# A change to a kernel

A Trainium2 kernel in raw Bass. Each change is traced through the code before it is run; then its result is given, and at the end why.

## The inputs

From the reference program:

~~~python
kernel_name = 'mk_prb_d2_jaxref_r8_09b2d6'
~~~

The reference program's inputs, by name, type and shape:

~~~text
L0_attn_x: float32 [8, 512, 128]
L0_attn_norm_w: float32 [128]
L0_attn_Wq: float32 [128, 128]
L0_attn_Wk: float32 [128, 128]
L0_attn_Wv: float32 [128, 128]
L0_attn_Wqf: float32 [8, 16]
L0_attn_Wkf: float32 [8, 16]
L0_attn_Wout: float32 [256, 128]
L0_ffn_w1_w: float32 [512, 128]
L0_ffn_w1_s: float32 [512]
L0_ffn_w2_w: float32 [512, 128]
L0_ffn_w2_s: float32 [512]
L0_ffn_h1_w: float32 [512, 512]
L0_ffn_h1_s: float32 [512]
L0_ffn_h2_w: float32 [512, 512]
L0_ffn_h2_s: float32 [512]
L0_ffn_w3_w: float32 [128, 512]
L0_ffn_w3_s: float32 [128]
L1_attn_Wq: float32 [128, 128]
L1_attn_bq: float32 [128]
L1_attn_Wk: float32 [128, 128]
L1_attn_bk: float32 [128]
L1_attn_Wv: float32 [128, 128]
L1_attn_bv: float32 [128]
L1_attn_Wo: float32 [128, 128]
L1_attn_bo: float32 [128]
L1_attn_ln_gamma: float32 [128]
L1_attn_ln_beta: float32 [128]
L1_ffn_Wg: float32 [8, 128]
L1_ffn_W1: float32 [8, 128, 512]
L1_ffn_b1: float32 [8, 512]
L1_ffn_W2: float32 [8, 512, 128]
L1_ffn_b2: float32 [8, 128]
~~~

## The kernel

This version passes the check below. Parts that the changes do not touch are left out, as marked.

~~~python
from contextlib import ExitStack
import math
import concourse.bass as bass
from concourse import mybir
F32 = mybir.dt.float32
F32R = mybir.dt.float32r
BF16 = mybir.dt.bfloat16
I32 = mybir.dt.int32
U32 = mybir.dt.uint32
ALU = mybir.AluOpType
ACT = mybir.ActivationFunctionType
AX_X = mybir.AxisListType.X
P = 128
NB, T = 8, 512
FIRST, LAST = 0, NB - 1
NT = T // P
H, D = 16, 8
G, HG = 4, 4
ROWS = 32
FC = 4
E = 8
WIN = 64
WQ = P + WIN
LIN, CAUSAL, SLIDE = range(3)
# ... lines 25 to 28 left out
TRI_AT = {0: 0, 1: 512, 3: 896, 2: 1024}
TRI_N = {j: T - P * j for j in range(NT)}
PROBS = 1280
SLIDE_AT = {j: WQ * j for j in range(NT)}
SLIDE_N = {j: min(WQ, T - P * j) for j in range(NT)}
SLOTS = 4
LOW = 2 * NT * WQ
SENT, PLACED = 3 * 16, HG * 16
SETUP_LOADS, FIRST_LOADS, GATE_LOADS, HIDDEN_LOADS, LATER_LOADS, EXPERT_LOADS = 5, 4, 6, 2, 17, 2
ROUTING = 6
K2 = 2
ROW = P + 2
STRIDE = NB * T + P
TILES = NB * T // P + E - 1
AFTER = E * STRIDE
REGION = AFTER + P * E
NOWHERE = 1 << 16
XB, OB, WB = 8, 4, 4
FULL = -(-((NB - 1) * T - E * (P - 1)) // P)
REST = TILES - FULL
READY = K2 * FULL
# ... lines 50 to 54 left out
PAIRS = G * GROUP
LIN_UNITS, CMAX_UNITS, CAUSAL_UNITS = tri_units("lin"), tri_units("cmax"), tri_units("causal")
SMAX_UNITS, SLIDE_UNITS = slide_units("smax"), slide_units("slide")
HALF = PAIRS // 2
# ... lines 59 to 68 left out
def turned_by(d):
# ... lines 70 to 75 stand in the diff
def pairs_order(before):
    units, a = [], 0
# ... lines 78 to 84 left out
    for d, (kind, n) in enumerate(maxima(before)):
# ... lines 86 to 97 left out
def slide_order(before, this, after):
    units = []
    for n in range(len(SLIDE_UNITS)):
# ... lines 101 to 103 left out
        units += ["q1", "k1"] if n == 8 and after else []
# ... lines 105 to 111 stand in the diff
def dense_order(this, after):
    units = ["h1_0"] if after else []
# ... lines 114 to 125 left out
MIXED, QUERIED, ROUTED, AT_MAXIMA = 2, 3, 8, 37
# ... lines 127 to 130 left out
    units = ["prefix"]
# ... lines 132 to 152 left out
    for unit in units:
# ... lines 154 to 169 left out
SHAPES = {
# ... lines 171 to 180 left out
def build(nc, dram, out):
    with ExitStack() as ctx:
        def sb(name, shape, dt=F32, where=ctx):
            return where.enter_context(nc.sbuf_tensor(name, shape, dt))
        def pb(name, shape=(P, 512)):
            return ctx.enter_context(nc.psum_tensor(name, list(shape), F32))
        wq, wk, wv, wqm = (sb(n, [P, P]) for n in ("wq_s", "wk_s", "wv_s", "wqm_s"))
# ... lines 188 to 194 stand in the diff
        wgT = sb("wgT_s", [P, E])
# ... lines 196 to 201 left out
        table = sb("table", [P, 1])
# ... lines 203 to 210 stand in the diff
        ot = sb("ot", [P, 2, T])
# ... lines 212 to 222 left out
        rows, pad_row = sb("rows", [P, NT, K2, ROW]), sb("pad_row", [P, ROW])
# ... lines 224 to 227 left out
        with ExitStack() as early:
            Q1, QM, K1 = sb("Q1", [P, G, T], F32R, early), sb("QM", [P, G, T], F32R, early), sb("K1", [P, H, T], F32R, early)
# ... lines 230 to 246 stand in the diff
        wqfT, wkfT = (probs[0:16, 1, P * n:P * (n + 1)] for n in range(2))
# ... lines 248 to 253 stand in the diff
            "cleared": 0, "halves_set": 0, "slots_set": 0, "slots2_set": 0, "keys1_cleared": 0, "keys2_cleared": 0, "setup_pe": 0, "setup_dve": 0, "setup_done": 0,
# ... lines 255 to 260 left out
            "masked0": H // 2, "masked1": H // 2, "masked2": H // 2, "slide_edge": H // 2, "slide_middle": H // 2,
# ... lines 262 to 268 stand in the diff
            counts[f"tile_loaded{n}"] = 0
# ... lines 270 to 273 left out
        S = {name: ctx.enter_context(nc.semaphore(name)) for name in counts}
        def due(name, sequence, count):
            (b, ahead), each = sequence, counts[name]
            return b * each + (ahead * each + count)
# ... lines 278 to 285 left out
        def full_sem(run, unit):
            return S[f"full{PLACE[run[0]][unit][0]}"]
        def taken_sem(run, unit):
            return S[f"taken{PLACE[run[0]][unit][0]}"]
        def full_at(run, unit):
            return in_bank(run, unit) + 1
        def taken_at(run, unit):
            return in_bank(run, unit) + 1
        def bank_of(run, unit):
            return bank[PLACE[run[0]][unit][0]]
# ... lines 296 to 308 left out
        slots_to = {"q1": Q1, "qm1": QM, "k1": K1, "q2": Q2, "k2": K2b}
        @block.sync
        def _(sp):
# ... lines 312 to 333 left out
            for dst, src in later_loads:
                sp.dma_start(dst, src).then_inc(S["later_weights"], 16)
# ... lines 336 to 360 stand in the diff
                send(name, halves[0], (0, 2) if name in ("k1", "k2") else (0, 1))
                sp.wait_ge(taken_sem(run, name), taken_at(run, name))
                send(name, halves[1], (1,) if name in ("k1", "k2") else (2,))
            def fetch_sent(sequence, name):
                sp.wait_ge(S[f"sent_{name}"], due(f"sent_{name}", sequence, SENT))
                fetch(name)
# ... lines 367 to 384 left out
            def body(run, before, this, after):
# ... lines 386 to 389 left out
                    place_max(run, "slide_max", mrow_s, Q1, "placed_s")
# ... lines 391 to 397 stand in the diff
                if not after:
                    load_experts(run)
                    sp.wait_ge(S["lists_ready"], 1)
                    sp.wait_ge(S["rows_sent"], due("rows_sent", (b, 0), 0))
                    load_tiles(0, XB)
# ... lines 403 to 423 stand in the diff
                run, lag = ("tail", NB), XB - 3
                sp.wait_ge(S["pads_counted"], 1)
                sp.wait_ge(S["routing_set"], ROUTING)
# ... lines 427 to 453 left out
            def load_tiles(first, behind):
                for i in range(first, behind):
                    if i >= XB:
# ... lines 457 to 467 stand in the diff
            body(("last", LAST), *PARTS["last"])
# ... lines 469 to 473 left out
        def _(pe):
            def to_bank(run, unit):
                free = in_bank(run, unit)
                if not isinstance(free, int) or free > 0:
                    pe.wait_ge(taken_sem(run, unit), free)
                return bank_of(run, unit)
            def wait_taken(run, unit):
                pe.wait_ge(taken_sem(run, unit), taken_at(run, unit))
            def turn(run, unit, tile, rows=P):
                to = to_bank(run, unit)
                for t in range(NT):
                    mm = pe.transpose(to[0:rows, t * P:(t + 1) * P], tile(t), ident[:, :])
                mm.then_inc(full_sem(run, unit), 1)
            def project(run, unit, w, x):
                pe.matmul(to_bank(run, unit)[:, :], w, x, start=True, stop=True).then_inc(full_sem(run, unit), 1)
            def project_rows(run, unit, x, w, n=P):
                to = to_bank(run, unit)
                for t in range(NT):
                    mm = pe.matmul(to[:, t * n:(t + 1) * n], x[:, t * P:(t + 1) * P], w, start=True, stop=True)
                mm.then_inc(full_sem(run, unit), 1)
            def dense(run, unit, w, src, c, parts=range(FC)):
                to = bank_of(run, unit) if parts[0] else to_bank(run, unit)
# ... lines 496 to 501 stand in the diff
                for at, left, right in parts:
                    mm = pe.matmul(to[:, at:at + right.shape[1]], left, right, start=True, stop=True, skip_group_check=True)
                mm.then_inc(full_sem(run, unit), 1)
# ... lines 505 to 537 left out
            def weigh(sequence, kind, g, other=None):
                V = V2 if kind == CAUSAL else V1
                if kind == SLIDE:
                    pe.wait_ge(S["slide_middle"], due("slide_middle", sequence, 2 * g + 2))
                    pe.wait_ge(S["slide_edge"], due("slide_edge", sequence, 2 * g + 2))
                else:
                    pe.wait_ge(S[f"masked{kind}"], due(f"masked{kind}", sequence, 2 * g + 2))
                if g:
                    pe.wait_ge(S[f"heads_copied{kind}"], due(f"heads_copied{kind}", sequence, g))
                elif other:
                    pe.wait_ge(S[f"heads_copied{other[0]}"], due(f"heads_copied{other[0]}", other[1], G))
                starts, widths, head = (SLIDE_AT, SLIDE_N, NT * WQ) if kind == SLIDE else (TRI_AT, TRI_N, PROBS)
                for j in range(NT):
                    for i in range(HG):
                        at = head * (i % 2) + starts[j]
                        mm = pe.matmul(heads[ROWS * i:ROWS * i + D + 1, P * j:P * j + widths[j]],
                                       V[:, j, HG * g + i, :], slot_of(kind, 2 * g + i // 2)[:, at:at + widths[j]],
                                       start=(j == 0), stop=(j == NT - 1), skip_group_check=True)
                mm.then_inc(S[f"heads_out{kind}"], 1)
            def turn_heads(run, sequence, kind, g):
                pe.wait_ge(S[f"heads_copied{kind}"], due(f"heads_copied{kind}", sequence, g + 1))
                turn(run, f"rows{kind}_{g}", lambda t: ot[:, g % 2, t * P:(t + 1) * P])
            def turn_attn(run, kind):
                wait_taken(run, f"rows{kind}_{G - 1}")
                turn(run, f"cols{kind}", lambda t: attn[:, t, :])
# ... lines 563 to 581 left out
            def mix_first(run):
                for kind in (LIN, SLIDE):
                    wait_taken(run, f"cols{kind}")
                to = to_bank(run, "mixed_first")
                for t in range(NT):
                    for n, kind in enumerate((LIN, SLIDE)):
                        mm = pe.matmul(to[:, t * P:(t + 1) * P], attnT[:, kind, t * P:(t + 1) * P], wout[:, n, :], start=(n == 0), stop=(n == 1))
                mm.then_inc(full_sem(run, "mixed_first"), 1)
# ... lines 590 to 609 left out
            def pairs_stage(run, before):
# ... lines 611 to 618 left out
                def beside_causal(n):
# ... lines 620 to 631 left out
                    if before and n in CAUSAL_TURN:
                        turn_heads(run, previous, CAUSAL, CAUSAL_TURN[n])
# ... lines 634 to 639 stand in the diff
                    while a < scores_by(before, d):
# ... lines 641 to 648 left out
# ... lines 649 to 654 stand in the diff
                    if (kind, n) == ("cmax", 7):
# ... lines 656 to 661 left out
            def slide_stage(run, before, this, after):
# ... lines 663 to 666 left out
                for n in range(len(SLIDE_UNITS)):
# ... lines 668 to 688 left out
                    if n in SLIDE_WEIGH and this:
# ... lines 690 to 696 stand in the diff
                        for c in range(FC):
                            project(run, f"gate{c}", w1T[:, c * P:(c + 1) * P], xnT[:, :])
                            project(run, f"up{c}", w2T[:, c * P:(c + 1) * P], xnT[:, :])
                    if n == 18 and before:
# ... lines 701 to 766 stand in the diff
                begun = ROUTED
                for n in range(PAIRS):
                    if n == 0:
# ... lines 770 to 777 stand in the diff
                    if n == HALF:
# ... lines 779 to 825 left out
            def run_tiles(first, behind):
                for i in range(first, behind):
                    if i + 2 < K2 * TILES:
                        tile_turn(i + 2)
                    if i + 1 < K2 * TILES:
                        tile_in(i + 1)
                    tile_back(i)
# ... lines 833 to 835 left out
# ... lines 836 to 856 stand in the diff
            def evacuate(run, unit, to, func, scale=1.0, bias=0.0):
                act.wait_ge(full_sem(run, unit), full_at(run, unit))
                return act.activation(to, bank_of(run, unit)[:, :], func, scale=scale, bias=bias)
            def split_hi(run, sequence, name, bias=0.0):
                evacuate(run, name, parts_of[name][0], ACT.Identity, bias=bias).then_inc(S[f"hi_{name}"], 1)
# ... lines 862 to 883 left out
            def gelu(run, unit, to, scale):
                evacuate(run, unit, to, ACT.Gelu, scale=scale).then_inc(taken_sem(run, unit), 1)
# ... lines 886 to 916 left out
            def slide_stage(run, before, this, after):
# ... lines 918 to 920 left out
                for n in range(len(SLIDE_UNITS)):
# ... lines 922 to 926 left out
                    if n == 4 and after:
                        evacuate(run, "hT1", hT[:, :], ACT.Identity, scale=norm_w[:, 0:1]).then_inc(taken_sem(run, "hT1"), 1)
                    if n == 8 and after:
                        split_hi(run, nxt, "q1")
# ... lines 931 to 941 stand in the diff
                if after:
# ... lines 943 to 950 stand in the diff
                        gelu(run, f"h2_{c}", hidden_c[c], sh2[:, c:c + 1])
# ... lines 952 to 955 left out
                    evacuate(run, "hT2", hT[:, :], ACT.Identity, scale=gamma[:, 0:1], bias=beta[:, 0:1]).then_inc(taken_sem(run, "hT2"), 1)
# ... lines 957 to 968 left out
                    act.wait_ge(taken_sem(run, "q2"), taken_at(run, "q2"))
# ... lines 970 to 976 left out
                    act.wait_ge(taken_sem(run, "h2_3"), taken_at(run, "h2_3"))
# ... lines 978 to 984 left out
            def weigh_tile(i):
# ... lines 986 to 988 left out
                act.activation(tile_out[:, i % OB, :], tile_out_bank(i), ACT.Identity, scale=tile_rows[:, i % XB, P:P + 1]).then_inc(S["tile_weighed"], 1)
            def run_tiles(first, behind):
                for i in range(first, behind):
# ... lines 992 to 999 stand in the diff
            dense_stage(("opening", -1), False, True)
# ... lines 1001 to 1017 left out
        def _(pool):
# ... lines 1019 to 1060 left out
            def add_tile(i):
# ... lines 1062 to 1069 left out
                pool.indirect_dma_start(out=out.rearrange("b t d -> (b t) d"),
# ... lines 1071 to 1076 stand in the diff
                for p in range(H // 2):
# ... lines 1078 to 1080 left out
                for p in range(H // 2):
                    if p == 7 and after:
# ... lines 1083 to 1092 stand in the diff
                    pool.wait_ge(S["stored"], due("stored", now, 0))
                pool.tensor_tensor(y[:, :, :], x1[:, :, :], bo1[:, :].unsqueeze(1).to_broadcast([P, NT, P]), ALU.add)\
                    .then_inc(S["y_init"], 1)
# ... lines 1096 to 1101 stand in the diff
            def set_routing():
                pool.iota(counted[:, 0:NT], [[P, NT]], base=0, channel_multiplier=1).then_inc(S["routing_set"], 1)
                pool.wait_ge(S["routing_set"], 1)
                pool.tensor_copy(token[:, :], counted[:, 0:NT]).then_inc(S["routing_set"], 1)
# ... lines 1106 to 1111 left out
                pool.tensor_copy(base[:, :], counted[:, 0:K2 * E]).then_inc(S["routing_set"], 1)
# ... lines 1113 to 1133 left out
            pool.memset(euler[:, :, :], math.e)
# ... lines 1135 to 1145 stand in the diff
                body(("steady", b), *PARTS["steady"])
# ... lines 1147 to 1157 left out
        def _(dve):
# ... lines 1159 to 1247 left out
                dve.wait_ge(taken_sem(run, "logits"), taken_at(run, "logits"))
# ... lines 1249 to 1285 left out
                dve.tensor_copy(pad_at[:, :], base[:, :]).then_inc(S["pads_counted"], 1)
# ... lines 1287 to 1334 left out
                    dve.sem_inc(S["lists_ready"], 1)
# ... lines 1336 to 1356 left out
                    dve.sem_inc(S["lists_ready"], 1)
# ... lines 1358 to 1370 left out
            def add_mixed(run, sequence):
                dve.wait_ge(S["y_init"], due("y_init", sequence, 1))
# ... lines 1373 to 1383 stand in the diff
                _, b = run
# ... lines 1385 to 1424 left out
            def slide_stage(run, before, this, after):
# ... lines 1426 to 1429 left out
                for n in range(len(SLIDE_UNITS)):
# ... lines 1431 to 1445 left out
                    if n in (14, 22, 31) and this:
# ... lines 1447 to 1453 stand in the diff
                        add_mixed(run, previous)
# ... lines 1455 to 1459 left out
                    mask_middle(run, H // 2 - 1)
# ... lines 1461 to 1474 stand in the diff
                    dve.wait_ge(taken_sem(run, "mixed_first"), taken_at(run, "mixed_first"))
                    dve.sem_inc(S["x1_ready"], 1)
# ... lines 1477 to 1491 left out
                    dve.wait_ge(full_sem(run, "v2"), full_at(run, "v2"))
                    dve.tensor_tensor(V2[:, :, :, 0:D], bank_of(run, "v2")[:, :].rearrange("p (t h d) -> p t h d", t=NT, d=D),
                                      bv1[:, :].rearrange("p (h d) -> p h d", d=D).unsqueeze(1).to_broadcast([P, NT, H, D]), ALU.add)\
                        .then_inc(taken_sem(run, "v2"), 1)
# ... lines 1496 to 1533 left out
            def run_tiles(first, behind):
                for i in range(first + 2, min(behind + 2, K2 * TILES)):
                    stage_tile(i)
                    take_xT(i)
# ... lines 1538 to 1581 left out
        "wv": c(i["L0_attn_Wv"]), "wqfT": c(np.tile(np.transpose(i["L0_attn_Wqf"]), (1, H))),
# ... lines 1583 to 1602 left out
    dram = {name: nc.dram_tensor(f"in_{name}", shape, F32, kind="ExternalInput").ap() for name, shape in SHAPES.items()}
# ... lines 1604 to 1607 left out
~~~

## The check

Each version is built for the chip and then run in the instruction-level simulator with its race detector on. The run must end, and the outputs must be finite and agree with the reference within bounds. A version can fail by a data race, a semaphore race, a deadlock, NaN or inf, wrong values, a read of memory that it has not written, or a refusal by the build. The simulator fills memory that was never written with NaN and refuses most reads of bytes that still belong to an earlier tile. The race detector takes semaphore waits and drains, with what follows from them, as order. Queue order serves between TensorE's matmuls and transposes, except in the row-tile case below; on another engine it does not order a compute instruction's write after an earlier compute instruction's read, whatever the distance. It also counts as data races, when nothing orders them, two engines on one PSUM bank and 32-partition quadrant, reads included; two matmuls from different row tiles of one tiling mode into one bank and quadrant; and two Pool instructions in which different Q7 cores both read or both write the same 16 partitions, the cores being counted from each operand's start partition. A wait on an engine's compute instruction covers its earlier compute instructions. Most reads of SBUF or PSUM bytes last written under another tensor's name are refused, padding included.

## Change 1, to the kernel above

~~~diff
--- before.py
+++ after.py
@@ -70,6 +70,7 @@
     return {AHEAD + HALF + 2: 0, AHEAD + PAIRS + 2: 1}.get(d)
 LIN_WEIGH, LIN_TURN = {16: 0, 26: 1, 36: 2}, {23: 0, 33: 1}
 CAUSAL_WEIGH, CAUSAL_TURN = {16: 0, 26: 1, 36: 2}, {23: 0, 33: 1}
+GATES_AT = len(SLIDE_UNITS) // 2 - 1
 SLIDE_WEIGH, SLIDE_TURN = {12: 0, 20: 1, 30: 2}, {17: 0, 25: 1}
 def turned_at(before):
     return 31 if before else 0
@@ -105,7 +106,7 @@
         units += [f"rows{CAUSAL}_3"] if n == 10 and before else []
         units += ["qm1"] if n == 10 and after else []
         units += [f"cols{CAUSAL}"] if n == 13 and before else []
-        units += [f"{which}{c}" for c in range(FC) for which in ("gate", "up")] if n == 14 and after else []
+        units += [f"{which}{c}" for c in range(FC) for which in ("gate", "up")] if n == GATES_AT and after else []
         units += ["mixed_causal"] if n == 18 and before else []
         units += [f"rows{SLIDE}_{SLIDE_TURN[n]}"] if n in SLIDE_TURN and this else []
     return units
@@ -188,7 +189,10 @@
         wout = sb("wout_s", [P, 2, P])
         norm_w, gamma, beta, bq1, bk1 = (sb(n + "_s", [P, 1]) for n in ("norm_w", "gamma", "beta", "bq1", "bk1"))
         w1T, w2T = sb("w1T_s", [P, T]), sb("w2T_s", [P, T])
-        h1T, h2T, w3T = sb("h1T_s", [P, FC, T]), sb("h2T_s", [P, FC, T]), sb("w3T_s", [P, FC, P])
+        with ExitStack() as later:
+            h1T, h2T = sb("h1T_high", [P, FC, T], F32R, later), sb("h2T_high", [P, FC, T], F32R, later)
+        h1T_whole, h2T_whole = sb("h1T_s", [P, FC, T]), sb("h2T_s", [P, FC, T])
+        w3T = sb("w3T_s", [P, FC, P])
         s1, s2, sh1, sh2 = (sb(n + "_s", [P, FC]) for n in ("s1", "s2", "sh1", "sh2"))
         bv1, bo1 = (sb(n + "_s", [P, P]) for n in ("bv1", "bo1"))
         wq1, wk1, wv1, wo1 = (sb(n + "_s", [P, P]) for n in ("wq1", "wk1", "wv1", "wo1"))
@@ -203,8 +207,13 @@
         x_in, xa, xs, xn, hrow = (sb(n, [P, NT, P]) for n in ("x_in", "xa", "xs", "xn", "hrow"))
         xnT, hT = sb("xnT_s", [P, T]), sb("hT_s", [P, T])
         bn, mv, pw, rs = sb("bn", [P, NT, 6]), sb("mv", [P, NT, 2]), sb("pw", [P, 2, NT]), sb("rs", [P, 2, NT])
-        Q2, K2b = sb("Q2", [P, G, T], F32R), sb("K2", [P, H, T], F32R)
+        Q2 = sb("Q2", [P, G, T], F32R)
+        with ExitStack() as aside:
+            K2b = sb("K2", [P, H, T], F32R, aside)
+        whole_b = sb("whole_b", [P, H, T])[:, H // 2:H // 2 + FC, :]
         V1, V2 = sb("V1", [P, NT, H, D + 1]), sb("V2", [P, NT, H, D + 1])
+        with ExitStack() as aside:
+            high = sb("probs_high", [P, SLOTS, 2 * PROBS], F32R, aside)
         probs = sb("probs", [P, SLOTS, 2 * PROBS])
         mx_c, mx_s = sb("mx_c", [P, 2, H * NT // 2]), sb("mx_s", [P, P])
         mrow_c, mrow_s = [sb(f"mrow_c{n}", [H * NT // 2, P], F32R) for n in range(2)], sb("mrow_s", [H * NT, P], F32R)
@@ -230,17 +239,22 @@
         W1, W2 = sb("W1_s", [P, E, T]), sb("W2_s", [P, E, FC, P])
         w_in, w_out = sb("w_in", [P, WB, T]), sb("w_out", [P, WB, T])
         hidden_a, hidden_b = ([probs[:, n + c // 2, LOW + T * (c % 2):LOW + T * (c % 2 + 1)] for c in range(FC)] for n in (0, 2))
+        high_a, high_b = ([high[:, n + c // 2, LOW + T * (c % 2):LOW + T * (c % 2 + 1)] for c in range(FC)] for n in (0, 2))
         hidden_c = [probs[:, 2 + c // 3, T * (c % 3):T * (c % 3 + 1)] for c in range(FC)]
         spare = sb("spare", [P, T // 2])
         masked = [x.bitcast(BF16)[:, T * n:T * (n + 1)]
                   for x, parts in ((hT[:, :], 2), (xnT[:, :], 2), (hrow[:, :, :].rearrange("p t n -> p (t n)"), 2), (spare[:, :], 1)) for n in range(parts)]
-        work = h2T[:, 2:FC, :].rearrange("p c t -> p (c t)")
-        late = h1T[:, :, :].rearrange("p c t -> p (c t)")
+        HALVES = {"k1": slice(0, H // 2), "k2": slice(H // 2, H)}
+        low_a, low_h1 = [K1[:, c, :] for c in range(FC)], K1[:, FC:2 * FC, :]
+        low_b, low_h2 = [K2b[:, H // 2 + c, :] for c in range(FC)], K2b[:, H // 2 + FC:H, :]
+        whole_a = W2[:, 0:FC, :, :].rearrange("p e c n -> p e (c n)")
+        work = h2T_whole[:, 2:FC, :].rearrange("p c t -> p (c t)")
+        late = h1T_whole[:, :, :].rearrange("p c t -> p (c t)")
         tile_rows = late[:, 0:XB * ROW].rearrange("p (n c) -> p n c", c=ROW)
         tile_out = late[:, XB * ROW:XB * ROW + OB * P].rearrange("p (n c) -> p n c", c=P)
         tile_xT = late[:, XB * ROW + OB * P:XB * ROW + (OB + 2) * P].rearrange("p (n c) -> p n c", c=P)
         tile_b1 = late[:, XB * ROW + (OB + 2) * P:XB * ROW + (OB + 2) * P + WB * FC].rearrange("p (n c) -> p n c", c=FC)
-        tile_hidden = [h2T[:, n, :] for n in range(2)]
+        tile_hidden = [h2T_whole[:, n, :] for n in range(2)]
         wqT, blocks, bdm = (probs[:, 0, P * n:P * (n + 1)] for n in range(3))
         causal_f, slide_f = x1[:, 0, :], x1[:, 1:3, :].rearrange("p a n -> p (a n)")[:, 0:WQ]
         s3 = y[:, 0, :]
@@ -248,6 +262,7 @@
         bank = [pb(f"bank{i}") for i in range(BANKS)]
         heads = pb("heads")
         scratch = {n: nc.dram_tensor(f"slots_of_{n}", (H, ROWS, T), F32, kind="Internal").ap() for n in ("q1", "k1", "qm1", "q2", "k2")}
+        low_of = {n: nc.dram_tensor(f"low_of_{n}", (P, FC, T), F32, kind="Internal").ap() for n in ("h1", "h2")}
         sorted_rows = nc.dram_tensor("sorted_rows", (K2 * REGION, ROW), F32, kind="Internal").ap()
         counts = {
             "setup_weights": 0, "first_weights": 0, "gate_weights": 0, "masks_ready": 0, "h1_weights": 0, "h2_weights": 0, "later_weights": 0, "expert_weights": 0, "w3_scaled": 0,
@@ -262,7 +277,8 @@
             "heads_out0": G, "heads_out1": G, "heads_out2": G, "heads_copied0": G, "heads_copied1": G, "heads_copied2": G,
             "x1_ready": 1, "shifted": 1, "exped": 1, "gated": 1, "picked": 1, "placed": 1, "rows_filled": 2, "gates_filled": 1,
             "token_laps": 1, "hidden_ready": 1, "third_added": 1, "rows_sent": NT * K2 * 16,
-            "late_k2": 0, "placed_last": 0, "late_q2": 0, "routing_set": 0, "after_sent": 0, "pads_sent": 0, "pads_counted": 0, "list_laps": 0, "lists_ready": 0,
+            "low_made": 0, "whole_split": 0, "split_laps": 0, "low_saved_h1": 0, "low_saved_h2": 0, "a_high": FC, "a_low": FC, "b_low": FC, "low_h1": 16, "low_h2": 16,
+            "keys1_restored": 1, "keys2_restored": 1, "upper_k1": PLACED, "upper_k2": PLACED, "placed_last": 0, "upper_q2": 0, "routing_set": 0, "after_sent": 0, "pads_sent": 0, "pads_counted": 0, "list_laps": 0, "lists_ready": 0,
             "tile_staged": 0, "tile_turned": 0, "tile_xT_ready": 0, "tile_hidden_full": 0, "tile_gelu": 0, "tile_out_full": 0, "tile_weighed": 0,
         }
         for n in range(XB):
@@ -336,25 +352,33 @@
             sp.wait_ge(S["cleared"], 1)
             sp.dma_start(b2[0:E, :], dram["b2"]).then_inc(S["later_weights"], 16)
             assert len(later_loads) + 1 == LATER_LOADS
-            def set_keys(name, cleared, parts, sem):
+            def set_keys(name, cleared, parts, sem, groups):
                 sp.wait_ge(S[cleared], parts)
                 for i in range(HG):
                     row = ROWS * i + 3 * D
-                    sp.dma_start(slots_to[name][row:row + D, i:H:HG, :].bitcast(F32), scratch[name].rearrange("(g i) r t -> i r g t", i=HG)[i][3 * D:4 * D])\
+                    sp.dma_start(slots_to[name][row:row + D, HG * groups.start + i:HG * groups.stop:HG, :].bitcast(F32),
+                                 scratch[name].rearrange("(g i) r t -> i r g t", i=HG)[i][3 * D:4 * D, groups])\
                         .then_inc(S[sem], 16)
             def send(name, part, slots):
                 view = scratch[name].rearrange("h (s d) t -> s h d t", d=D)
                 for s in slots:
                     sp.dma_start(view[s], part.bitcast(F32)).then_inc(S[f"sent_{name}"], 16)
-            def fetch(name, groups=slice(0, G), sem="slots"):
+            LOWER, UPPER = slice(0, G // 2), slice(G // 2, G)
+            def fetch(name, groups=slice(0, G), sem="slots", restored=False):
                 to = slots_to[name]
                 if name in ("k1", "k2"):
-                    by_row = scratch[name].rearrange("(g i) r t -> i r g t", i=HG)
+                    by_row, rows = scratch[name].rearrange("(g i) r t -> i r g t", i=HG), 4 * D if restored else 3 * D
                     for i in range(HG):
-                        sp.dma_start(to[ROWS * i:ROWS * i + 3 * D, HG * groups.start + i:HG * groups.stop:HG, :].bitcast(F32), by_row[i][0:3 * D, groups])\
+                        sp.dma_start(to[ROWS * i:ROWS * i + rows, HG * groups.start + i:HG * groups.stop:HG, :].bitcast(F32), by_row[i][0:rows, groups])\
                             .then_inc(S[f"{sem}_{name}"], 16)
                 else:
                     sp.dma_start(to[:, groups, :].bitcast(F32), scratch[name].rearrange("(g i) r t -> (i r) g t", i=HG)[:, groups]).then_inc(S[f"{sem}_{name}"], 16)
+            def save_low(name, low, made):
+                sp.wait_ge(S["low_made"], made)
+                sp.dma_start(low_of[name], low.bitcast(F32)).then_inc(S[f"low_saved_{name}"], 16)
+            def load_low(name, low):
+                sp.wait_ge(S[f"low_saved_{name}"], 16)
+                sp.dma_start(low.bitcast(F32), low_of[name]).then_inc(S[f"low_{name}"], 16)
             def split_and_send(run, sequence, name):
                 halves = parts_of[name]
                 sp.wait_ge(S[f"hi_{name}"], due(f"hi_{name}", sequence, 1))
@@ -391,7 +415,15 @@
                 if after:
                     for name in ("q1", "k1", "qm1"):
                         split_and_send(run, (b, 1), name)
+                if part == "first":
+                    save_low("h2", low_h2, 2)
+                    set_keys("k2", "keys2_cleared", 1, "slots2_set", LOWER)
                 if this and after:
+                    sp.wait_ge(taken_sem(run, SLIDE_UNITS[GATES_AT]), taken_at(run, SLIDE_UNITS[GATES_AT]))
+                    load_low("h1", low_h1)
+                    if before:
+                        sp.wait_ge(taken_sem(run, CAUSAL_UNITS[-1]), taken_at(run, CAUSAL_UNITS[-1]))
+                        load_low("h2", low_h2)
                     load_x((b, 1), (b + 2) & (NB - 1))
                 if before and this:
                     store(run, b - 1)
@@ -403,21 +435,28 @@
                 if after:
                     if this:
                         sp.wait_ge(taken_sem(run, SLIDE_UNITS[-1]), taken_at(run, SLIDE_UNITS[-1]))
-                    fetch_sent((b, 1), "k1")
+                    sp.wait_ge(S["sent_k1"], due("sent_k1", (b, 1), SENT))
+                    fetch("k1", UPPER, "upper")
                     fetch_sent((b, 1), "qm1")
                     fetch_sent((b, 1), "q1")
+                    if this:
+                        sp.wait_ge(S["keys1_restored"], due("keys1_restored", (b, 0), 1))
+                    fetch("k1", LOWER, restored=True)
                 if this:
                     split_and_send(run, (b, 0), "k2")
                     if before:
                         sp.wait_ge(S["heads_out1"], due("heads_out1", (b, -1), G))
                     if after:
-                        fetch_sent((b, 0), "k2")
+                        sp.wait_ge(S["sent_k2"], due("sent_k2", (b, 0), SENT))
+                        fetch("k2", LOWER)
                         fetch_sent((b, 0), "q2")
+                        sp.wait_ge(S["keys2_restored"], due("keys2_restored", (b, 0), 1))
+                        fetch("k2", UPPER, "upper", restored=True)
                     else:
                         load_tiles(XB, XB + 2)
                         for name in ("k2", "q2"):
                             sp.wait_ge(S[f"sent_{name}"], due(f"sent_{name}", (b, 0), SENT))
-                        for half, sem in ((slice(0, G // 2), "slots"), (slice(G // 2, G), "late")):
+                        for half, sem in ((LOWER, "slots"), (UPPER, "upper")):
                             fetch("k2", half, sem)
                             fetch("q2", half, sem)
             def tail():
@@ -457,11 +496,11 @@
                         sp.wait_ge(S[f"tile_added{(i - XB) % OB}"], 16 * ((i - XB) // OB + 1))
                     row = sp.value_load(list_r[0:1, i:i + 1], min_val=0, max_val=K2 * REGION - P)
                     sp.dma_start(tile_rows[:, i % XB, :], sorted_rows[bass.ds(row, P), :]).then_inc(S[f"tile_loaded{i % XB}"], 16)
-            set_keys("k1", "keys1_cleared", 2, "slots_set")
+            set_keys("k1", "keys1_cleared", 2, "slots_set", UPPER)
             load_x((0, 0), 1)
             body(("opening", -1), *PARTS["opening"])
             set_slots(("k2", "q2"), "slots2_set")
-            set_keys("k2", "keys2_cleared", 1, "slots2_set")
+            save_low("h1", K2b[:, FC:2 * FC, :], 1)
             body(("first", FIRST), *PARTS["first"])
             for b in range(1, LAST):
                 body(("steady", b), *PARTS["steady"])
@@ -496,6 +535,14 @@
                 for k in parts:
                     mm = pe.matmul(to[:, :], w[:, k, c * P:(c + 1) * P], src[k], start=(k == 0), stop=(k == FC - 1))
                 if parts[-1] == FC - 1:
+                    mm.then_inc(full_sem(run, unit), 1)
+            def dense_low(run, unit, layer, c, terms=range(3 * FC)):
+                w, w_low, x, x_low = layer
+                to = bank_of(run, unit) if terms[0] else to_bank(run, unit)
+                for n in terms:
+                    left, right = ((w, x), (w_low, x), (w, x_low))[n // FC]
+                    mm = pe.matmul(to[:, :], left[:, n % FC, c * P:(c + 1) * P], right[n % FC], start=(n == 0), stop=(n == 3 * FC - 1))
+                if terms[-1] == 3 * FC - 1:
                     mm.then_inc(full_sem(run, unit), 1)
             def scores_into(run, unit, parts):
                 to = to_bank(run, unit)
@@ -634,6 +681,7 @@
                     if n == turned_at(before):
                         turn_max(run, "slide_max", mx_s[:, :], SMAX_UNITS[-1])
                 pe.wait_ge(S["slots_k1"], due("slots_k1", now, PLACED))
+                pe.wait_ge(S["upper_k1"], due("upper_k1", now, PLACED))
                 pe.wait_ge(S["slots_qm1"], due("slots_qm1", now, 16))
                 a = 0
                 for d, (kind, n) in enumerate(maxima(before)):
@@ -649,6 +697,8 @@
                     if (kind, n) == ("cmax", 0):
                         pe.wait_ge(S["slots_k2"], due("slots_k2", previous, PLACED))
                         pe.wait_ge(S["slots_q2"], due("slots_q2", previous, 16))
+                    if (kind, n) == ("cmax", HALF):
+                        pe.wait_ge(S["upper_k2"], due("upper_k2", previous, PLACED))
                     slide_max(run, n) if kind == "smax" else causal_max(run, n)
                     if d == 5 and before:
                         prefix(run, previous)
@@ -690,7 +740,7 @@
                         weigh(now, SLIDE, SLIDE_WEIGH[n], (CAUSAL, previous) if before else (LIN, now))
                     if n == 13 and before:
                         turn_attn(run, CAUSAL)
-                    if n == 14 and after:
+                    if n == GATES_AT and after:
                         wait_taken(run, "xnT1")
                         if not this:
                             pe.wait_ge(S["gate_weights"], 16 * GATE_LOADS)
@@ -701,66 +751,77 @@
                         mix_causal(run)
                     if n in SLIDE_TURN and this:
                         turn_heads(run, now, SLIDE, SLIDE_TURN[n])
-            def dense_stage(run, this, after):
-                _, b = run
+            def first_dense(run):
+                pe.wait_ge(S["h1_weights"], 16 * HIDDEN_LOADS)
+                for c in range(FC):
+                    wait_taken(run, f"up{c}")
+                whole = h1T_whole, h2T_whole
+                dense(run, "h1_0", whole[0], hidden_a, 0)
+                dense(run, "h1_1", whole[0], hidden_a, 1)
+                project_rows(run, "v1", hT, wv[:, :])
+                dense(run, "h1_2", whole[0], hidden_a, 2)
+                dense(run, "h1_3", whole[0], hidden_a, 3)
+                for c in range(FC):
+                    wait_taken(run, f"h1_{c}")
+                pe.wait_ge(S["h2_weights"], 16 * HIDDEN_LOADS)
+                for c in range(FC):
+                    dense(run, f"h2_{c}", whole[1], hidden_b, c)
+            def dense_stage(run, after):
+                part, b = run
                 now = (b, 0)
+                layer1, layer2 = (h1T, low_h1, high_a, low_a), (h2T, low_h2, high_b, low_b)
                 if after:
-                    if not this:
-                        pe.wait_ge(S["h1_weights"], 16 * HIDDEN_LOADS)
-                    for c in range(FC):
-                        wait_taken(run, f"up{c}")
-                    dense(run, "h1_0", h1T, hidden_a, 0)
-                if this:
-                    turn_heads(run, now, SLIDE, 2)
+                    if part == "first":
+                        pe.wait_ge(S["whole_split"], 2)
+                    pe.wait_ge(S["low_h1"], due("low_h1", now, 16))
+                    pe.wait_ge(S["a_low"], due("a_low", now, FC))
+                    dense_low(run, "h1_0", layer1, 0)
+                turn_heads(run, now, SLIDE, 2)
                 if after:
-                    dense(run, "h1_1", h1T, hidden_a, 1)
-                if this:
-                    weigh(now, SLIDE, 3)
+                    dense_low(run, "h1_1", layer1, 1)
+                weigh(now, SLIDE, 3)
                 if after:
                     project_rows(run, "v1", hT, wv[:, :])
-                    dense(run, "h1_2", h1T, hidden_a, 2)
-                if this:
-                    turn_heads(run, now, SLIDE, 3)
+                    dense_low(run, "h1_2", layer1, 2)
+                turn_heads(run, now, SLIDE, 3)
                 if after:
-                    dense(run, "h1_3", h1T, hidden_a, 3)
-                if this:
-                    turn_attn(run, SLIDE)
+                    dense_low(run, "h1_3", layer1, 3)
+                turn_attn(run, SLIDE)
                 if after:
                     for c in range(FC):
                         wait_taken(run, f"h1_{c}")
-                    if not this:
-                        pe.wait_ge(S["h2_weights"], 16 * HIDDEN_LOADS)
-                    dense(run, "h2_0", h2T, hidden_b, 0)
-                if this:
-                    mix_first(run)
-                if this and not after:
+                    if part != "first":
+                        pe.wait_ge(S["low_h2"], due("low_h2", (b, -1), 16))
+                    dense_low(run, "h2_0", layer2, 0, range(2 * FC))
+                    pe.wait_ge(S["b_low"], due("b_low", now, FC))
+                    dense_low(run, "h2_0", layer2, 0, range(2 * FC, 3 * FC))
+                mix_first(run)
+                if after:
+                    dense_low(run, "h2_1", layer2, 1)
+                    dense_low(run, "h2_2", layer2, 2, range(6))
+                else:
                     begin_tiles(run)
                     run_tiles(0, MIXED)
+                pe.wait_ge(S["hrow2"], due("hrow2", now, 1))
+                turn(run, "hT2", lambda t: hrow[:, t, :])
                 if after:
-                    dense(run, "h2_1", h2T, hidden_b, 1)
+                    dense_low(run, "h2_2", layer2, 2, range(6, 9))
+                wait_taken(run, "hT2")
+                project(run, "k2", wk1[:, :], hT[:, :])
+                project(run, "q2", wq1[:, :], hT[:, :])
                 if after:
-                    dense(run, "h2_2", h2T, hidden_b, 2, range(2) if this else range(FC))
-                if this:
-                    pe.wait_ge(S["hrow2"], due("hrow2", now, 1))
-                    turn(run, "hT2", lambda t: hrow[:, t, :])
-                    if after:
-                        dense(run, "h2_2", h2T, hidden_b, 2, range(2, 3))
-                    wait_taken(run, "hT2")
-                    project(run, "k2", wk1[:, :], hT[:, :])
-                    project(run, "q2", wq1[:, :], hT[:, :])
-                    if not after:
-                        run_tiles(MIXED, QUERIED)
-                    if after:
-                        dense(run, "h2_2", h2T, hidden_b, 2, range(3, FC))
-                    pe.wait_ge(S["xn2"], due("xn2", now, 1))
-                    turn(run, "xnT2", lambda t: xn[:, t, :])
-                    project_rows(run, "v2", hT, wv1[:, :])
-                    wait_taken(run, "xnT2")
-                    project_rows(run, "logits", xnT, wgT[:, :], E)
-                    if not after:
-                        run_tiles(QUERIED, ROUTED)
+                    dense_low(run, "h2_2", layer2, 2, range(9, 3 * FC))
+                else:
+                    run_tiles(MIXED, QUERIED)
+                pe.wait_ge(S["xn2"], due("xn2", now, 1))
+                turn(run, "xnT2", lambda t: xn[:, t, :])
+                project_rows(run, "v2", hT, wv1[:, :])
+                wait_taken(run, "xnT2")
+                project_rows(run, "logits", xnT, wgT[:, :], E)
                 if after:
-                    dense(run, "h2_3", h2T, hidden_b, 3)
+                    dense_low(run, "h2_3", layer2, 3)
+                else:
+                    run_tiles(QUERIED, ROUTED)
             def tail_stage(run):
                 previous = (LAST, 0)
                 prefix(run, previous)
@@ -770,8 +831,8 @@
                         pe.wait_ge(S["slots_k2"], due("slots_k2", previous, PLACED))
                         pe.wait_ge(S["slots_q2"], due("slots_q2", previous, 16))
                     if n == HALF:
-                        pe.wait_ge(S["late_k2"], PLACED)
-                        pe.wait_ge(S["late_q2"], 16)
+                        pe.wait_ge(S["upper_k2"], due("upper_k2", previous, PLACED))
+                        pe.wait_ge(S["upper_q2"], 16)
                     causal_max(run, n)
                     if n == 15:
                         turn_gates(run, previous)
@@ -836,21 +897,21 @@
             pe.matmul(bank[BANKS - 2][:, P:2 * P], wqT, bdm, start=True, stop=True).then_inc(S["setup_pe"], 1)
             pe.wait_ge(S["first_weights"], 16 * FIRST_LOADS)
             slide_stage(("opening", -1), False, False, True)
-            dense_stage(("opening", -1), False, True)
+            first_dense(("opening", -1))
             pe.wait_ge(S["slots_set"], 16 * (3 + HG))
             pairs_stage(("first", FIRST), False)
             pe.wait_ge(S["routing_set"], ROUTING)
-            pe.wait_ge(S["slots2_set"], 16 * (2 + HG))
             pe.wait_ge(S["later_weights"], 16 * LATER_LOADS)
             slide_stage(("first", FIRST), *PARTS["first"])
-            dense_stage(("first", FIRST), True, True)
+            dense_stage(("first", FIRST), True)
+            pe.wait_ge(S["slots2_set"], 16 * (2 + HG))
             for b in range(1, LAST):
                 pairs_stage(("steady", b), True)
                 slide_stage(("steady", b), *PARTS["steady"])
-                dense_stage(("steady", b), True, True)
+                dense_stage(("steady", b), True)
             pairs_stage(("last", LAST), True)
             slide_stage(("last", LAST), *PARTS["last"])
-            dense_stage(("last", LAST), True, False)
+            dense_stage(("last", LAST), False)
             tail_stage(("tail", NB))
         @block.scalar
         def _(act):
@@ -931,11 +992,15 @@
                         split_hi(run, nxt, "k1")
                     if n == 10 and after:
                         split_hi(run, nxt, "qm1")
-                    if n == 14 and after:
+                    if n == GATES_AT and after:
                         if not this:
                             act.wait_ge(S["gate_weights"], 16 * GATE_LOADS)
                         for c in range(FC):
                             evacuate(run, f"gate{c}", hidden_a[c], ACT.Silu, scale=s1[:, c:c + 1]).then_inc(taken_sem(run, f"gate{c}"), 1)
+                    if GATES_AT + 3 <= n < GATES_AT + 3 + FC and this and after:
+                        c = n - GATES_AT - 3
+                        act.wait_ge(taken_sem(run, f"up{c}"), taken_at(run, f"up{c}"))
+                        act.activation(high_a[c], whole_a[:, c, :], ACT.Identity).then_inc(S["a_high"], 1)
             def dense_stage(run, this, after):
                 part, b = run
                 now = (b, 0)
@@ -943,8 +1008,12 @@
                     if not this:
                         act.wait_ge(S["h1_weights"], 16 * HIDDEN_LOADS)
                         act.wait_ge(S["h2_weights"], 16 * HIDDEN_LOADS)
+                    if part == "first":
+                        act.wait_ge(S["whole_split"], 2)
                     for c in range(FC):
-                        gelu(run, f"h1_{c}", hidden_b[c], sh1[:, c:c + 1])
+                        if this:
+                            evacuate(run, f"h1_{c}", whole_b[:, c, :], ACT.Gelu, scale=sh1[:, c:c + 1])
+                        gelu(run, f"h1_{c}", high_b[c] if this else hidden_b[c], sh1[:, c:c + 1])
                     if this:
                         act.wait_ge(S["heads_out2"], due("heads_out2", now, G))
                     for c in range(2):
@@ -992,8 +1061,8 @@
                     if i + 1 < K2 * TILES:
                         tile_gelu(i + 1)
                     weigh_tile(i)
-            for dst, src, sem in ((sh1[:, :], dram["sh1"], "h1_weights"), (h1T[:, :, :], dram["h1T"].rearrange("(c p) n -> p c n", p=P), "h1_weights"),
-                                  (sh2[:, :], dram["sh2"], "h2_weights"), (h2T[:, :, :], dram["h2T"].rearrange("(c p) n -> p c n", p=P), "h2_weights")):
+            for dst, src, sem in ((sh1[:, :], dram["sh1"], "h1_weights"), (h1T_whole[:, :, :], dram["h1T"].rearrange("(c p) n -> p c n", p=P), "h1_weights"),
+                                  (sh2[:, :], dram["sh2"], "h2_weights"), (h2T_whole[:, :, :], dram["h2T"].rearrange("(c p) n -> p c n", p=P), "h2_weights")):
                 act.dma_start(dst, src).then_inc(S[sem], 16)
             act.wait_ge(S["first_weights"], 16 * FIRST_LOADS)
             slide_stage(("opening", -1), False, False, True)
@@ -1071,6 +1140,15 @@
                                         out_offset=bass.IndirectOffsetOnAxis(ap=tile_rows[:, i % XB, P + 1:P + 2].bitcast(U32), axis=0),
                                         in_=tile_out[:, i % OB, :], in_offset=None, bounds_check=NB * T - 1, oob_is_err=False,
                                         compute_op=ALU.add).then_inc(S[f"tile_added{i % OB}"], 16)
+            def split_weights(nth, w, to, high, low, last):
+                opening = ("opening", -1)
+                pool.wait_ge(full_sem(opening, last), full_at(opening, last))
+                pool.tensor_copy(high, w[:, :, :]).then_inc(S["split_laps"], 1)
+                pool.wait_ge(S["split_laps"], 2 * nth - 1)
+                pool.tensor_tensor(low, w[:, :, :], high.bitcast(F32), ALU.subtract).then_inc(S["low_made"], 1)
+                pool.wait_ge(S["low_made"], nth)
+                pool.tensor_copy(to[:, :, :], high.bitcast(F32)).then_inc(S["whole_split"], 1)
+                pool.sem_inc(S["split_laps"], 1)
             def body(run, before, this, after):
                 _, b = run
                 now, nxt, previous = (b, 0), (b, 1), (b, -1)
@@ -1083,10 +1161,17 @@
                         power(nxt, 1)
                     if before:
                         mask_tri(run, previous, CAUSAL, CAUSAL_UNITS, p)
+                if not before:
+                    split_weights(2, h2T_whole, h2T, K2b[:, H // 2:H // 2 + FC, :], low_h2, "h2_3")
+                    pool.wait_ge(S["low_saved_h1"], 16)
+                    pool.memset(K2b[:, 0:H // 2, :].bitcast(F32), 0.0).then_inc(S["keys2_cleared"], 1)
                 for p in range(H // 2):
                     mask_slide(run, p)
                     if p == 1 and after:
                         add_input(nxt)
+                if after:
+                    pool.wait_ge(full_sem(run, "h1_3"), full_at(run, "h1_3"))
+                    pool.memset(K1[:, HALVES["k1"], :].bitcast(F32), 0.0).then_inc(S["keys1_restored"], 1)
                 power(now, 2)
                 pool.wait_ge(S["x1_ready"], due("x1_ready", now, 1))
                 if before:
@@ -1096,6 +1181,9 @@
                 if not after:
                     for i in range(QUERIED):
                         add_tile(i)
+                if after:
+                    pool.wait_ge(full_sem(run, "h2_3"), full_at(run, "h2_3"))
+                    pool.memset(K2b[:, HALVES["k2"], :].bitcast(F32), 0.0).then_inc(S["keys2_restored"], 1)
                 pool.wait_ge(S["shifted"], due("shifted", now, 1))
                 pool.tensor_tensor(ex[:, :, :], euler[:, :, :], lgs[:, :, :], ALU.pow).then_inc(S["exped"], 1)
                 fill_rows(now)
@@ -1135,11 +1223,11 @@
             pool.memset(causal_neg[:, 0:T - P], 0.0)
             pool.memset(b2[:, :], 0.0)
             pool.memset(gatesT[:, :], 0.0).then_inc(S["cleared"], 1)
-            pool.memset(K2b[:, :, :].bitcast(F32), 0.0).then_inc(S["keys2_cleared"], 1)
             set_routing()
             pool.wait_ge(S["later_weights"], 16 * LATER_LOADS)
             pool.tensor_tensor(w3T[:, :, :], w3T[:, :, :], s3.unsqueeze(1).to_broadcast([P, FC, P]), ALU.mult).then_inc(S["w3_scaled"], 1)
             send_after()
+            split_weights(1, h1T_whole, h1T, K2b[:, 0:FC, :], K2b[:, FC:2 * FC, :], "h1_3")
             pool.wait_ge(S["masks_ready"], 1)
             body(("first", FIRST), *PARTS["first"])
             for b in range(1, LAST):
@@ -1373,11 +1461,17 @@
                 dve.wait_ge(full_sem(run, "mixed_causal"), full_at(run, "mixed_causal"))
                 dve.tensor_tensor(y[:, :, :], bank_of(run, "mixed_causal")[:, :].rearrange("p (t n) -> p t n", n=P), y[:, :, :], ALU.add)\
                     .then_inc(taken_sem(run, "mixed_causal"), 1)
-            def gate(run, c):
+            def gate(run, c, to):
                 dve.wait_ge(taken_sem(run, f"gate{c}"), taken_at(run, f"gate{c}"))
                 dve.wait_ge(full_sem(run, f"up{c}"), full_at(run, f"up{c}"))
-                dve.scalar_tensor_tensor(out=hidden_a[c], in0=bank_of(run, f"up{c}")[:, :], scalar=s2[:, c:c + 1],
+                dve.scalar_tensor_tensor(out=to, in0=bank_of(run, f"up{c}")[:, :], scalar=s2[:, c:c + 1],
                                          in1=hidden_a[c], op0=ALU.mult, op1=ALU.mult).then_inc(taken_sem(run, f"up{c}"), 1)
+            def low_gate(now, c):
+                dve.wait_ge(S["a_high"], due("a_high", now, c + 1))
+                dve.tensor_tensor(low_a[c], whole_a[:, c, :], hidden_a[c], ALU.subtract).then_inc(S["a_low"], 1)
+            def low_hidden(run, now, c):
+                dve.wait_ge(taken_sem(run, f"h1_{c}"), taken_at(run, f"h1_{c}"))
+                dve.tensor_tensor(low_b[c], whole_b[:, c, :], hidden_b[c], ALU.subtract).then_inc(S["b_low"], 1)
             def take_gates(run):
                 take(run, "gatesT", gatesT[0:E, :], lambda x: x[0:E, :])
             def pairs_stage(run, before, after):
@@ -1447,7 +1541,9 @@
                         copy_heads(now, SLIDE, (n - 14) // 8)
                     if n == 16 and after:
                         for c in range(FC):
-                            gate(run, c)
+                            gate(run, c, whole_a[:, c, :] if this else hidden_a[c])
+                    if GATES_AT + 5 <= n < GATES_AT + 5 + FC and this and after:
+                        low_gate(now, n - GATES_AT - 5)
                     if n in (18, 26) and this:
                         divide_rows(run, now, SLIDE, (n - 18) // 8)
                     if n == 19 and before:
@@ -1461,14 +1557,23 @@
             def dense_stage(run, this, after):
                 _, b = run
                 now, nxt = (b, 0), (b, 1)
+                low = this and after
                 if this:
                     divide_rows(run, now, SLIDE, 2)
+                    if low:
+                        low_hidden(run, now, 0)
                     copy_heads(now, SLIDE, 3)
                 if after:
                     take(run, "v1", V1[:, :, :, 0:D].rearrange("p t h d -> p (t h) d"), v_heads)
                 if this:
+                    if low:
+                        low_hidden(run, now, 1)
                     divide_rows(run, now, SLIDE, 3)
+                    if low:
+                        low_hidden(run, now, 2)
                     take(run, f"cols{SLIDE}", attnT[:, SLIDE, :])
+                    if low:
+                        low_hidden(run, now, 3)
                     dve.wait_ge(full_sem(run, "mixed_first"), full_at(run, "mixed_first"))
                     dve.tensor_tensor(x1[:, :, :], bank_of(run, "mixed_first")[:, :].rearrange("p (t n) -> p t n", n=P), xs[:, :, :], ALU.add)\
                         .then_inc(taken_sem(run, "mixed_first"), 1)
~~~

### Trace

1. Hunks in diff order.
- `GATES_AT` moves the gate and up projections from slide unit 14 to `len(SLIDE_UNITS) // 2 - 1`, in the unit order and on PE and ACT.
- `h1T`, `h2T` become F32R tensors `h1T_high`, `h2T_high`, allocated in an `ExitStack` that closes before `h1T_s`, `h2T_s`.
- `K2` is released before `whole_b`, and `probs_high` before `probs`.
- New views: `high_a/b`, `low_a/b`, `low_h1/h2`, `whole_a`. New DRAM `low_of`. New semaphores.
- SP: key fetches are split into LOWER and UPPER; `save_low` and `load_low` are added.
- PE: `dense_low` has 12 terms per unit; `first_dense` keeps the fp32 path for the opening.
- ACT: copies `whole_a` to `high_a`, and writes two Gelus per h1 unit.
- Pool: `split_weights` and two restoring memsets. DVE: `low_gate`, `low_hidden`.

2. Overlays. `Q1`, `QM` take 4*512*4 = 8192 bytes each per partition and `K1` takes 32768. After `early` closes, `W1` takes 8*512*4 = 16384 and `W2` takes 16384. If a released range is used from its start again, `W2` lies on `K1[:, 0:8]`, and `whole_a = W2[:, 0:FC]` lies on `K1[:, 0:4]`, which is `low_a`. In the same way `whole_b` is heads 8 to 11 of `K2`, which is `low_b`. `h1T` and `h1T_whole` are one range, and `high` and `probs` are one range: both are 4*2560 words. That reading fits the in-place shape of the code. So every exchange between such a pair crosses a tensor name, and each crossing needs checking.

3. Do the weight splits read under the right name? For nth = 1, `pool.tensor_copy(high, w[:, :, :])` reads `h1T_s`, which the ACT queue's DMA wrote. `low` is `w` minus `high.bitcast(F32)`; the bitcast stays in tensor `K2`, which the copy wrote. `to` is then written as `h1T_high` from `K2`. PE later reads `h1T` as `h1T_high`. Names agree at each read. The waits are `split_laps >= 1`, then `low_made >= 1`; at nth = 2 they are `split_laps >= 3` (two from the first call, one new) and `low_made >= 2`. The start waits for full of `h1_3` or `h2_3` of the opening, so PE has finished with the fp32 weights.

4. Is `K2` reused too soon? Call 1 uses heads 0 to 7. SP runs `save_low("h1", K2b[:, FC:2 * FC, :], 1)` before `body(("first", ...))`, and Pool waits `low_saved_h1 >= 16` before the memset of heads 0 to 7. Call 2 uses heads 8 to 15, disjoint from those. ACT waits `whole_split >= 2` before its first write of `whole_b` over heads 8 to 11, so Pool's temporary has been read by then. This is ordered.

5. Gate path in part "first", c = 0. ACT writes `hidden_a[0]` (tensor `probs`, slot 0, words 1536 to 2047) with Silu and raises taken of `gate0`. DVE at n == 16 runs `gate(run, 0, whole_a[:, 0, :])`: it reads `hidden_a[0]` as `probs`, last written as `probs`, and writes `W2`. That much agrees.

6. Next, ACT at n == GATES_AT + 3 waits taken of `up0` and runs `act.activation(high_a[c], whole_a[:, c, :], ACT.Identity)`. Its read of `W2` matches DVE's write, and its write over DVE's earlier read of `hidden_a[0]` is ordered by that wait. The output is `high_a[0] = high[:, 0, 1536:2048]`, which is tensor `probs_high`. Those bytes are now last written as `probs_high`.

7. At n == GATES_AT + 5 DVE runs `low_gate(now, 0)`: it waits `a_high` for 1 and then `dve.tensor_tensor(low_a[c], whole_a[:, c, :], hidden_a[c], ALU.subtract)`. The third operand is `hidden_a[0]`, a view of `probs`. Does anything write these bytes as `probs` between steps 6 and 7? Slide probabilities fill 0 to LOW = 2*4*192 = 1536 and stop where this view starts. The next Silu into it belongs to the next body. So the read asks tensor `probs` for bytes that `probs_high` wrote last, and the check refuses exactly that read. `split_weights` takes the other form, `high.bitcast(F32)`, which keeps the tensor's name; `low_gate` does not. Trips c = 1 to 3 do the same at words 2048 to 2559 of slot 0 and in slot 1.

8. Could both names count as one tensor? They come from two `nc.sbuf_tensor` calls, "probs_high" and "probs", the first released before the second is made. If the ranges did not coincide, `hidden_a[0]` would still hold the plain Silu value and the subtraction would give a wrong low part, so the other reading does not save the version.

9. `low_hidden` repeats the pattern. ACT's second Gelu in the first body writes `high_b[c]` (`probs_high`, slots 2 and 3) and DVE subtracts `hidden_b[c]` (`probs`). The opening wrote `hidden_b` as `probs`, but the later write is under the other name. This comes after `low_gate`.

10. PE operands: `dense_low` multiplies `h1T`, `low_h1`, `high_a`, `low_a`, all F32R tensors, with start at n == 0 and stop at n == 11. Split ranges such as `range(6)`, `range(6, 9)`, `range(9, 12)` cover 0 to 11 once. The hT2, k2 and q2 matmuls in between go to the banks of their own units; the bank table is left out.

11. Does a wait cycle stop the run before step 7? Pool in "first" needs `h2_3` of the opening and SP's `low_saved_h1`; SP needs only `low_made >= 1` for that save once the lines before it (`set_slots`, left out) are through. SP's `save_low("h2", ...)` and `set_keys("k2", ...)` need `low_made >= 2` and `keys2_cleared >= 1`, which Pool gives before its slide loop. SP's `load_low("h1", low_h1)` waits only for slide unit GATES_AT and `low_saved_h1`. The `keys1_restored` and `keys2_restored` waits stand later than the first `low_gate`. No cycle shows in the printed lines up to there.

12. Is K1 still read when the overlay is written? DVE writes `whole_a` after full of `up{c}`, and PE issues those projections after slide unit GATES_AT. If the first half of the units covers heads 0 to 7, queue order on PE closes it; the unit table is left out. `load_low("h1", ...)` waits taken of that same unit.

13. Weighing. The overlays of weights and keys keep their names at every read traced here, and the new waits up to the gates can be met. The certain fault is the read of `hidden_a[c]` after ACT wrote the bytes as `probs_high`; it is met on every schedule, in the first body, before the matching `hidden_b` read. The forecast is a refused read of bytes that belong to another tensor.

Verdict before the run: it reads memory that it has not written, or goes out of bounds (chance of passing: 13 in 100).

### Result

The version read memory that it had not written, or went out of bounds.

~~~text
RuntimeError: Attempt to read data for sbuf tensor probs (id: 61) accessed memory that's potentially conflicting with
  - probs_high (line 185, 
~~~

## Trying a fix

Step 7 found this read: the refused tensor `probs` (id 61) is `hidden_a[c]` in `low_gate`, and `probs_high` is the name under which ACT wrote `high_a[c]`. Step 9's `low_hidden` has the same slip. Both subtrahends need the high tensor's own F32 view, as `split_weights` uses. Line 185 only marks the allocation helper.

~~~diff
--- before.py
+++ after.py
@@ -1469,8 +1469,8 @@
             def low_gate(now, c):
                 dve.wait_ge(S["a_high"], due("a_high", now, c + 1))
-                dve.tensor_tensor(low_a[c], whole_a[:, c, :], hidden_a[c], ALU.subtract).then_inc(S["a_low"], 1)
+                dve.tensor_tensor(low_a[c], whole_a[:, c, :], high_a[c].bitcast(F32), ALU.subtract).then_inc(S["a_low"], 1)
             def low_hidden(run, now, c):
                 dve.wait_ge(taken_sem(run, f"h1_{c}"), taken_at(run, f"h1_{c}"))
-                dve.tensor_tensor(low_b[c], whole_b[:, c, :], hidden_b[c], ALU.subtract).then_inc(S["b_low"], 1)
+                dve.tensor_tensor(low_b[c], whole_b[:, c, :], high_b[c].bitcast(F32), ALU.subtract).then_inc(S["b_low"], 1)
             def take_gates(run):
                 take(run, "gatesT", gatesT[0:E, :], lambda x: x[0:E, :])
~~~

Each subtraction now reads the high part under the name ACT wrote last, after the existing `a_high` or taken wait, and the bytes, shapes and arithmetic stay the same. No count or space total moves. The remaining risk is a second fault hidden behind the first: the in-place writes across `W2` and `K1` or `whole_b` and `K2`, the restored key halves, or a cycle through the left-out bank table. A pass is somewhat more likely than not. Chance of passing: 64 in 100.

The patched version passed the check.

The run confirms that the two renamed operands leave no fault that the check finds (the patched version was not run on a chip). It does not test either changed line alone. That `low_gate` was refused first follows from the code, not from this run: DVE runs `low_gate` in the slide stage, before `low_hidden` in the dense stage. On coinciding ranges the patch only quiets the check: the same bytes are read after the same waits. It adds no order and gives up nothing of the change; no further place to mend shows in the printed lines.

## Why change 1 failed

The deciding rule is in the check: most reads of bytes last written under another tensor's name are refused, this one among them. Before the change the gated and hidden parts had one name for writer and reader, so the rule had nothing to refuse. If the two equal-sized tensors start at one address, a chip would read the rounded values either way: only the checker objects (not run on a chip).

The trace in hindsight. Step 7 decided it, with the write supplied by step 6 and the second place by step 9.

The recount holds: LOW is 2*4*192 = 1536, a slot is 2*1280 = 2560 words, and `split_laps` must reach 3 at the second split.

The first result settles the overlap that step 2 assumed for this pair. Step 10's banks and step 12's order of K1 heads rested on left-out lines; the patched version shows no fault there in the simulator.

To carry over. When a change lays a second tensor over a buffer and moves a write to the new name, check every later read of those bytes for a view that still belongs to the old tensor, even where addresses, values and waits agree.
